# Chunk placement in the X and Y buffers: all the slack moved to X, alternate blocks stored in mirrored order, and the T-phase matmul order rearranged

A Trainium2 kernel in raw Bass, reviewed for correctness before it was run.

## The reference

~~~python
import numpy as np
import jax
import jax.numpy as jnp
def _softmax(x, axis=-1):
    return jax.nn.softmax(x, axis=axis)
def _gelu(x):
    return jax.nn.gelu(x, approximate=True)
def _silu(x):
    return jax.nn.silu(x)
def _sigmoid(x):
    return jax.nn.sigmoid(x)
def _layernorm(x, axis=-1, eps=1e-05):
    m = jnp.mean(x, axis=axis, keepdims=True)
    v = jnp.var(x, axis=axis, keepdims=True)
    return (x - m) / jnp.sqrt(v + eps)
def _scatter_add(tgt, idx, src, axis=0):
    return tgt.at[idx].add(src)
def _segment_sum(src, seg, n):
    return jax.ops.segment_sum(src, seg, n)
kernel_name = 'mk_conv_seq_d2_conv_nchw16_r2_a29974'
def setup_inputs(seed: int=0):
    np.random.seed(seed)
    _w = jnp.asarray
    def _rec_inputs():
        import jax
        import jax.numpy as jnp
        _gk = jax.random.key(seed)
        x = -7.109e-05 + 0.9999 * jax.random.normal(jax.random.fold_in(_gk, 1), (1, 16, 1024, 1024), jnp.float32)
        return x
    x = _rec_inputs()
    def _L0_conv_setup():
        import jax, jax.numpy as jnp
        import numpy as np
        B, H, T, S = (1, 16, 1024, 1024)
        G, I = (1, 2)
        M = H // G
        key = jax.random.key(seed)
        ks = jax.random.split(key, 8)
        scale = 0.02
        return {'inputs': jax.random.normal(ks[0], (B, H, T, S), dtype=jnp.float32), 'w': jax.random.normal(ks[1], (G, M, M), dtype=jnp.float32) * scale, 'qw1': jax.random.normal(ks[2], (B, T, G, I, M), dtype=jnp.float32) * scale, 'qw2': jax.random.normal(ks[3], (B, T, G, I, M), dtype=jnp.float32) * scale, 'kw1': jax.random.normal(ks[4], (B, S, G, I, M), dtype=jnp.float32) * scale, 'kw2': jax.random.normal(ks[5], (B, S, G, I, M), dtype=jnp.float32) * scale, 'qdd': jax.random.normal(ks[6], (B, T, G, M), dtype=jnp.float32) * scale, 'kdd': jax.random.normal(ks[7], (B, S, G, M), dtype=jnp.float32) * scale}
    _L0_conv_all = _L0_conv_setup()
    _L0_conv_in = {k: v for k, v in _L0_conv_all.items() if k in ('w', 'qw1', 'qw2', 'kw1', 'kw2', 'qdd', 'kdd')}
    del _L0_conv_all
    def _L1_conv_setup():
        import jax, jax.numpy as jnp
        import numpy as np
        B, H, T, S = (1, 16, 1024, 1024)
        G, I = (1, 2)
        M = H // G
        key = jax.random.key(seed)
        ks = jax.random.split(key, 8)
        scale = 0.02
        return {'inputs': jax.random.normal(ks[0], (B, H, T, S), dtype=jnp.float32), 'w': jax.random.normal(ks[1], (G, M, M), dtype=jnp.float32) * scale, 'qw1': jax.random.normal(ks[2], (B, T, G, I, M), dtype=jnp.float32) * scale, 'qw2': jax.random.normal(ks[3], (B, T, G, I, M), dtype=jnp.float32) * scale, 'kw1': jax.random.normal(ks[4], (B, S, G, I, M), dtype=jnp.float32) * scale, 'kw2': jax.random.normal(ks[5], (B, S, G, I, M), dtype=jnp.float32) * scale, 'qdd': jax.random.normal(ks[6], (B, T, G, M), dtype=jnp.float32) * scale, 'kdd': jax.random.normal(ks[7], (B, S, G, M), dtype=jnp.float32) * scale}
    _L1_conv_all = _L1_conv_setup()
    _L1_conv_in = {k: v for k, v in _L1_conv_all.items() if k in ('w', 'qw1', 'qw2', 'kw1', 'kw2', 'qdd', 'kdd')}
    del _L1_conv_all
    return {'x': x, 'L0_conv_w': _L0_conv_in['w'], 'L0_conv_qw1': _L0_conv_in['qw1'], 'L0_conv_qw2': _L0_conv_in['qw2'], 'L0_conv_kw1': _L0_conv_in['kw1'], 'L0_conv_kw2': _L0_conv_in['kw2'], 'L0_conv_qdd': _L0_conv_in['qdd'], 'L0_conv_kdd': _L0_conv_in['kdd'], 'L1_conv_w': _L1_conv_in['w'], 'L1_conv_qw1': _L1_conv_in['qw1'], 'L1_conv_qw2': _L1_conv_in['qw2'], 'L1_conv_kw1': _L1_conv_in['kw1'], 'L1_conv_kw2': _L1_conv_in['kw2'], 'L1_conv_qdd': _L1_conv_in['qdd'], 'L1_conv_kdd': _L1_conv_in['kdd']}
def reference(x, L0_conv_w, L0_conv_qw1, L0_conv_qw2, L0_conv_kw1, L0_conv_kw2, L0_conv_qdd, L0_conv_kdd, L1_conv_w, L1_conv_qw1, L1_conv_qw2, L1_conv_kw1, L1_conv_kw2, L1_conv_qdd, L1_conv_kdd):
    import jax
    import jax.numpy as jnp
    def _L0_conv_ref(inputs, w, qw1, qw2, kw1, kw2, qdd, kdd):
        import jax, jax.numpy as jnp
        import numpy as np
        B, H, T, S = (1, 16, 1024, 1024)
        G, I = (1, 2)
        M = H // G
        b, h, t, s = inputs.shape
        x = inputs.reshape(b, G, h // G, t, s)
        wI = w + jnp.eye(w.shape[-1], dtype=w.dtype)
        ret = jnp.einsum('BGMTS,GMN->BGNTS', x, wI)
        hq = jnp.einsum('BGMTS,BTGIM->BGITS', x, qw1)
        ret = ret + jnp.einsum('BGITS,BTGIM->BGMTS', hq, qw2)
        hk = jnp.einsum('BGMTS,BSGIM->BGITS', x, kw1)
        ret = ret + jnp.einsum('BGITS,BSGIM->BGMTS', hk, kw2)
        ret = ret + x * qdd.transpose(0, 2, 3, 1)[:, :, :, :, None]
        ret = ret + x * kdd.transpose(0, 2, 3, 1)[:, :, :, None, :]
        return ret.reshape(b, h, t, s)
    def _L1_conv_ref(inputs, w, qw1, qw2, kw1, kw2, qdd, kdd):
        import jax, jax.numpy as jnp
        import numpy as np
        B, H, T, S = (1, 16, 1024, 1024)
        G, I = (1, 2)
        M = H // G
        b, h, t, s = inputs.shape
        x = inputs.reshape(b, G, h // G, t, s)
        wI = w + jnp.eye(w.shape[-1], dtype=w.dtype)
        ret = jnp.einsum('BGMTS,GMN->BGNTS', x, wI)
        hq = jnp.einsum('BGMTS,BTGIM->BGITS', x, qw1)
        ret = ret + jnp.einsum('BGITS,BTGIM->BGMTS', hq, qw2)
        hk = jnp.einsum('BGMTS,BSGIM->BGITS', x, kw1)
        ret = ret + jnp.einsum('BGITS,BSGIM->BGMTS', hk, kw2)
        ret = ret + x * qdd.transpose(0, 2, 3, 1)[:, :, :, :, None]
        ret = ret + x * kdd.transpose(0, 2, 3, 1)[:, :, :, None, :]
        return ret.reshape(b, h, t, s)
    def _gn(v, G=8, eps=1e-05):
        B_, C_, H_, W_ = v.shape
        g = v.reshape(B_, G, C_ // G, H_, W_)
        m = jnp.mean(g, axis=(2, 3, 4), keepdims=True)
        s = jnp.var(g, axis=(2, 3, 4), keepdims=True)
        return ((g - m) / jnp.sqrt(s + eps)).reshape(v.shape)
    def _ln_c(v, eps=1e-06):
        m = jnp.mean(v, axis=1, keepdims=True)
        s = jnp.var(v, axis=1, keepdims=True)
        return (v - m) / jnp.sqrt(s + eps)
    def _ln_t(v, eps=1e-05):
        m = jnp.mean(v, axis=-1, keepdims=True)
        s = jnp.var(v, axis=-1, keepdims=True)
        return (v - m) / jnp.sqrt(s + eps)
    def _to_tokens(v):
        B_, C_, H_, W_ = v.shape
        return v.reshape(B_, C_, H_ * W_).transpose(0, 2, 1)
    def _from_tokens(t, like):
        B_, C_, H_, W_ = like.shape
        return t.transpose(0, 2, 1).reshape(B_, C_, H_, W_)
    x = _L0_conv_ref(x, L0_conv_w, L0_conv_qw1, L0_conv_qw2, L0_conv_kw1, L0_conv_kw2, L0_conv_qdd, L0_conv_kdd)
    x = _L1_conv_ref(x, L1_conv_w, L1_conv_qw1, L1_conv_qw2, L1_conv_kw1, L1_conv_kw2, L1_conv_qdd, L1_conv_kdd)
    return x
_drawn_inputs = setup_inputs
def setup_inputs(seed=0):
    import zlib
    import numpy as np
    out = dict(_drawn_inputs(seed))
    spreads = {}
    factors = {'L0_conv_qw1': 8.0,
     'L0_conv_qw2': 8.0,
     'L0_conv_kw1': 8.0,
     'L0_conv_kw2': 8.0,
     'L0_conv_qdd': 2.851,
     'L0_conv_kdd': 2.847,
     'L1_conv_qw1': 8.0,
     'L1_conv_qw2': 8.0,
     'L1_conv_kw1': 8.0,
     'L1_conv_kw2': 8.0,
     'L1_conv_qdd': 2.851,
     'L1_conv_kdd': 2.847}
    for name, (base, spread) in spreads.items():
        noise = np.random.default_rng([zlib.crc32(name.encode()), seed]).standard_normal(out[name].shape)
        drawn = base * np.exp(spread * noise) if base else spread * noise
        out[name] = jnp.asarray(drawn.astype(out[name].dtype))
    for name, factor in factors.items():
        out[name] = (out[name] * factor).astype(out[name].dtype)
    return out
~~~

## The kernel before

This version passed the check below.

~~~python
import concourse.bass as bass
from concourse import mybir
from contextlib import ExitStack
P = 128
CH = 16
T, S = 1024, 1024
HALVES = 2
HALF = P // HALVES
PARTS = HALF // CH
EIGHTHS = HALVES * PARTS
COLS = S // EIGHTHS
WIDE = COLS // HALVES
ROWS = 128
BLOCKS = T // ROWS
RANK = 2
LAYERS = 2
PAIR = 2
PAIRS = ROWS // PAIR
CHUNK = 8
CHUNKS = ROWS // CHUNK
CHUNK2 = CHUNK // PAIR
SLACK = 3
NARROW = 4
GROUPS = WIDE // NARROW
INDEX = HALVES * NARROW
FEW = 4
QUADS = CHUNK // FEW
RING = 2
SLOTS = 4
OUT_SLOTS = 4
LAG = 2
SKEW = 2
QUARTERS = 4
QUARTER = COLS // QUARTERS
UNITS = QUARTERS * RANK
SIDE = COLS // 2
FIRST_ROWS = 32
PROD_FIRST = 2
PROD_OPS = 4
PROD_STORE = 11
RT0_FROM = 5
X_AT = (9, 11, 13)
WARM = 12
WHOLE_FIRST = 8
EXTRA = WHOLE_FIRST
PARAMS = 2 * RANK * CH + CH
DMA = 16
FLAT = CHUNK * COLS
BANK = 512
QUAD = FEW * COLS
COPIES = 3
ADDS = 2
def cross_conv_kernel(nc, x, first_rows, row_params, col_left, col_right0, col_right1, w, products, out):
    f32 = mybir.dt.float32
    ALU = mybir.AluOpType
    ACT = mybir.ActivationFunctionType
    ctx = ExitStack()
    with ctx:
        def sb(name, shape):
            return ctx.enter_context(nc.sbuf_tensor(name, shape, f32))
        def sem(name):
            return ctx.enter_context(nc.semaphore(name))
        ALL = PAIRS + SLACK * CHUNK2
        X = sb("X", [P, ALL, COLS, PAIR])
        Y = sb("Y", [P, ALL, COLS, PAIR])
        OUT = sb("OUT", [P, OUT_SLOTS, CHUNK2, COLS, PAIR])
        RT = sb("RT", [P, LAYERS, ROWS, CH])
        RS = sb("RS", [P, LAYERS, COLS, CH])
        WA = sb("WA", [P, SLOTS, BANK])
        WB = sb("WB", [P, SLOTS, BANK])
        PROD = sb("PROD", [P, LAYERS, RANK, CH, CH])
        QP = sb("QP", [P, LAYERS, PARAMS])
        ident = sb("ident", [P, P])
        mask = sb("mask", [P, PARTS])
        mask8 = sb("mask8", [P, EIGHTHS])
        delta = sb("delta", [P, CH])
        later = RT[:, 1].rearrange("q t n -> q (t n)")
        KL = later[:, 0:LAYERS * (RANK + 1) * COLS].rearrange("q (l i s) -> q l i s", l=LAYERS, i=RANK + 1)
        at = LAYERS * (RANK + 1) * COLS
        WI = later[:, at:at + LAYERS * CH].rearrange("q (l n) -> q l n", l=LAYERS)
        at += LAYERS * CH
        QF = later[:, at:at + PARAMS]
        at += PARAMS
        PF = later[:, at:at + RANK * CH * CH].rearrange("q (i c n) -> q i c n", i=RANK, c=CH)
        at += RANK * CH * CH
        sel = later[:, at:at + P]
        KR0 = OUT[0:EIGHTHS, :, :, :, :].rearrange("q a b c d -> q (a b c d)")[:, 0:RANK * COLS * CH]
        KR1 = [buf[:, PAIRS:ALL, :, :].rearrange("q a b c -> q (a b c)")[:, 0:RANK * SIDE * CH]
               .rearrange("q (i s n) -> q i s n", i=RANK, s=SIDE) for buf in (Y, X)]
        PAS = ctx.enter_context(nc.psum_tensor("PA", [P, RING * HALVES, BANK], f32))
        PA = [PAS[:, i] for i in range(RING * HALVES)]
        PBS = ctx.enter_context(nc.psum_tensor("PB", [P, RING * HALVES, BANK], f32))
        PB = [PBS[:, i] for i in range(RING * HALVES)]
        FILLED = PA + PB
        x_loaded = [sem(f"x_loaded{j}") for j in range(CHUNKS)]
        first_loaded = sem("first_loaded")
        left_loaded = sem("left_loaded")
        right_loaded = [sem(f"right_loaded{h}") for h in range(3)]
        q_loaded = sem("q_loaded")
        ident_step = sem("ident_step")
        ident_ready = sem("ident_ready")
        sel_ready = sem("sel_ready")
        mask_ready = sem("mask_ready")
        wi_ready = sem("wi_ready")
        base_ready = sem("base_ready")
        right_full = sem("right_full")
        unit_step = sem("unit_step")
        right_done = sem("right_done")
        rs1_done = sem("rs1_done")
        zeros_ready = sem("zeros_ready")
        warmed = sem("warmed")
        dve_step = sem("dve_step")
        prod_step = sem("prod_step")
        first_prod = sem("first_prod")
        first_stored = sem("first_stored")
        prod_ready = sem("prod_ready")
        prod_stored = sem("prod_stored")
        rt_first = sem("rt_first")
        rt_loaded = [sem(f"rt_loaded{l}") for l in range(LAYERS)]
        wa_ready = sem("wa_ready")
        wb_even = sem("wb_even")
        wb_odd = sem("wb_odd")
        a_full = sem("a_full")
        a_done = sem("a_done")
        b_full = sem("b_full")
        b_done = sem("b_done")
        stored = [sem(f"stored{n}") for n in range(OUT_SLOTS)]
        def first_groups(j):
            return j + min(j, WHOLE_FIRST)
        def t1_groups(k):
            return first_groups(0) if first(k) else (CHUNKS + GROUPS) * k + EXTRA
        def s2_groups(k):
            return (CHUNKS + GROUPS) * k + CHUNKS + EXTRA
        def s1_groups(k):
            return (GROUPS + CHUNKS) * k
        def t2_groups(k):
            return (GROUPS + CHUNKS) * k + GROUPS
        def t1_done(k):
            return COPIES * (CHUNKS + GROUPS) * k
        def s2_done(k):
            return COPIES * (CHUNKS + GROUPS) * k + COPIES * CHUNKS
        def s1_done(k):
            return ADDS * (GROUPS + CHUNKS) * k
        def t2_done(k):
            return ADDS * (GROUPS + CHUNKS) * k + ADDS * GROUPS
        def wb_made(groups):
            return groups // 2
        def even_made(groups):
            return groups // 2 + 1
        def pair_place(k):
            return SLACK * CHUNK2 * (k % 2)
        def pair_at(k, j):
            if j >= SLACK:
                return CHUNK2 * j
            return CHUNK2 * j + PAIRS * (k % 2)
        def t2_chunk(o):
            return (o + SLACK) % CHUNKS
        def first(k):
            return isinstance(k, int) and k == 0
        def block_of(buf, k):
            return buf[:, bass.ds(pair_place(k), PAIRS), :, :]
        def rows_of(buf, k, j):
            return buf[:, bass.ds(pair_at(k, j), CHUNK2), :, :]
        def by_quads(buf):
            return buf.rearrange("q (d j) s f -> q d (j s f)", j=HALVES)
        def mixed(quads, n):
            apart = QUAD // HALVES + (SIDE * PAIR if n == 0 else -SIDE * PAIR)
            return bass.AP(quads.tensor, quads.offset + n * SIDE * PAIR,
                           [list(quads.ap[0]), list(quads.ap[1]), [apart, HALVES], [1, SIDE * PAIR]])
        def row_of(buf, k, j, part, d, e, f):
            return rows_of(buf, k, j)[part, PAIR * d:PAIR * (d + 1), WIDE * e:WIDE * (e + 1), f]
        def column(buf, k, part, i, v):
            return mixed(by_quads(block_of(buf, k))[part], i)[:, :, :, PAIR * v:PAIR * (v + 1)]
        def column_in(bank, v):
            return bank.rearrange("q (d j e) -> q d j e", j=HALVES, e=INDEX)[:, :, :, PAIR * v:PAIR * (v + 1)]
        def row_in(bank, d, f):
            return bank.rearrange("q (d s f) -> q d s f", d=QUADS, f=PAIR)[:, d, :, f]
        def two(banks, slot):
            return banks[:, HALVES * (slot % RING):HALVES * (slot % RING + 1)]
        def spread_quarter(engine, dst, compact, ready):
            shape = [P, CHUNK, PARTS, CH]
            r = compact.unsqueeze(2).broadcast_to(shape)
            m = mask[:, :].unsqueeze(1).unsqueeze(3).broadcast_to(shape)
            engine.tensor_tensor(dst.rearrange("q (t a n) -> q t a n", t=CHUNK, a=PARTS), r, m, ALU.mult
                                 ).then_inc(ready, 1)
        def spread_whole(engine, dst, compact, ready):
            shape = [P, FEW, EIGHTHS, CH]
            r = compact.unsqueeze(2).broadcast_to(shape)
            m = mask8[:, :].unsqueeze(1).unsqueeze(3).broadcast_to(shape)
            engine.tensor_tensor(dst.rearrange("q (t p n) -> q t p n", t=FEW, p=EIGHTHS), r, m, ALU.mult
                                 ).then_inc(ready, 1)
        def s1_weights(engine, g, ready):
            spread_quarter(engine, WB[:, g % SLOTS], RS[:, 0, INDEX * g:INDEX * (g + 1)], ready)
        def t2_weights(engine, o, ready):
            row = CHUNK * t2_chunk(o)
            spread_quarter(engine, WB[:, o % SLOTS], RT[:, 1, row:row + CHUNK], ready)
        block = ctx.enter_context(nc.Block())
        @block.sync
        def _(sp):
            def load_x(k, j):
                sp.dma_start(rows_of(X, k, j).rearrange("q a s c -> q (a s c)"),
                             x[bass.ds(k * CHUNKS + j, 1)].rearrange("b q v -> (b q) v")).then_inc(x_loaded[j], DMA)
            def store(k, o):
                sp.dma_start(out[bass.ds(k * CHUNKS + t2_chunk(o), 1)].rearrange("b q v -> (b q) v"),
                             OUT[:, o % OUT_SLOTS].rearrange("q a s c -> q (a s c)")
                             ).then_inc(stored[o % OUT_SLOTS], DMA)
            def load_right(h, p):
                sp.dma_start(KR1[h][CH * p:CH * (p + 1)].rearrange("q i s n -> q (i s n)"),
                             col_right1[h, p:p + 1].broadcast_to([CH, RANK * SIDE * CH])
                             ).then_inc(right_loaded[1 + h], DMA)
            def load_q(step):
                sp.dma_start(QP[:, :, :].rearrange("q l v -> q (l v)"),
                             row_params[bass.ds(step, 1)].rearrange("b t v -> (b t) v")).then_inc(q_loaded, DMA)
            def store_products(place, src, signal):
                sp.dma_start(products[bass.ds(place, 1)].rearrange("b c t n -> (b t) c n"), src).then_inc(signal, DMA)
            def load_part(place, l, p, first_row, rows, signal):
                sp.dma_start(RT[CH * p:CH * (p + 1), l, first_row:first_row + rows].rearrange("q t n -> q (t n)"),
                             products[bass.ds(place, 1), :, first_row:first_row + rows]
                             .rearrange("b c t n -> (b c) (t n)")).then_inc(signal, DMA)
            def load_rows(place, l, first_row, rows, signal):
                for p in range(EIGHTHS):
                    load_part(place, l, p, first_row, rows, signal)
            def s_phase(k, more):
                sp.wait_ge(prod_stored, DMA * LAYERS * (k + 1))
                if first(k):
                    sp.wait_ge(right_done, UNITS)
                    sp.wait_ge(rs1_done, len(KR1))
                else:
                    sp.wait_ge(wb_even, CHUNKS * (k - 1) + CHUNKS)
                    sp.wait_ge(wb_odd, CHUNKS * (k - 1) + CHUNKS)
                sp.wait_ge(wa_ready, s2_groups(k))
                for g in range(GROUPS):
                    rt1, rt0 = g < EIGHTHS, more and RT0_FROM <= g < RT0_FROM + EIGHTHS
                    slack = more and g in X_AT
                    if g and (rt1 or rt0 or slack):
                        sp.wait_ge(b_done, s1_done(k) + ADDS * g)
                    elif not g and not first(k):
                        sp.wait_ge(b_done, t2_done(k - 1) + ADDS * CHUNKS)
                    if rt1:
                        load_part(LAYERS * k + 1, 1, g, 0, ROWS, rt_loaded[1])
                    if rt0:
                        load_part(LAYERS * k, 0, g - RT0_FROM, 0, ROWS, rt_loaded[0])
                    if slack:
                        load_x(k + 1, X_AT.index(g))
            def t_phase(k, more, params):
                for o in range(CHUNKS):
                    sp.wait_ge(b_done, t2_done(k) + ADDS * (o + 1))
                    store(k, o)
                    if more and o + SLACK < CHUNKS:
                        load_x(k + 1, o + SLACK)
                    if more and o == PROD_STORE:
                        sp.wait_ge(prod_ready, LAYERS * (k + 2))
                        for l in range(LAYERS):
                            store_products(LAYERS * (k + 1) + l, PROD[:, l, 0], prod_stored)
                        if params:
                            load_q(k + 2)
            sp.dma_start(QF, first_rows).then_inc(first_loaded, DMA)
            sp.dma_start(KR0, col_right0).then_inc(right_loaded[0], DMA)
            sp.dma_start(KL.rearrange("q l i s -> q (l i s)"), col_left).then_inc(left_loaded, DMA)
            sp.dma_start(WI.rearrange("q l n -> q (l n)"),
                         w.unsqueeze(0).broadcast_to([EIGHTHS, CH, LAYERS * CH])).then_inc(left_loaded, DMA)
            load_x(0, 0)
            sp.wait_ge(first_prod, 1)
            store_products(BLOCKS * LAYERS, PF[:, 0], first_stored)
            load_x(0, 1)
            sp.wait_ge(first_stored, DMA)
            load_rows(BLOCKS * LAYERS, 0, 0, FIRST_ROWS, rt_first)
            load_x(0, 2)
            load_rows(BLOCKS * LAYERS, 0, FIRST_ROWS, ROWS - FIRST_ROWS, rt_loaded[0])
            load_q(0)
            pieces = [(h, p) for h in range(len(KR1)) for p in range(EIGHTHS)]
            for j in range(SLACK, CHUNKS):
                load_x(0, j)
                for h, p in pieces[2 * (j - SLACK):2 * (j - SLACK) + 2]:
                    load_right(h, p)
            sp.wait_ge(prod_ready, LAYERS)
            for l in range(LAYERS):
                store_products(l, PROD[:, l, 0], prod_stored)
            load_q(1)
            s_phase(0, True)
            t_phase(0, True, True)
            with sp.Fori(1, BLOCKS - 2) as k:
                s_phase(k, True)
                t_phase(k, True, True)
            s_phase(BLOCKS - 2, True)
            t_phase(BLOCKS - 2, True, False)
            s_phase(BLOCKS - 1, False)
            t_phase(BLOCKS - 1, False, False)
            for slot in stored:
                sp.wait_ge(slot, DMA * BLOCKS * CHUNKS // OUT_SLOTS)
        @block.gpsimd
        def _(pool):
            def t1_matrices(k, j):
                pool.wait_ge(rt_loaded[0], DMA * EIGHTHS * (k + 1))
                pool.wait_ge(a_full, t1_groups(k) + j - SLOTS + 1)
                spread_quarter(nc.gpsimd, WA[:, j % SLOTS], RT[:, 0, CHUNK * j:CHUNK * (j + 1)], wa_ready)
            def s2_matrices(k, g):
                pool.wait_ge(a_full, s2_groups(k) + g - SLOTS + 1)
                spread_quarter(nc.gpsimd, WA[:, g % SLOTS], RS[:, 1, INDEX * g:INDEX * (g + 1)], wa_ready)
            def s1_matrices(k, g):
                if not (first(k) and g < SLOTS):
                    pool.wait_ge(b_full, s1_groups(k) + g - SLOTS + 1)
                s1_weights(nc.gpsimd, g, wb_odd)
            def t2_matrices(k, o):
                pool.wait_ge(rt_loaded[1], DMA * EIGHTHS * (k + 1))
                pool.wait_ge(b_full, t2_groups(k) + o - SLOTS + 1)
                t2_weights(nc.gpsimd, o, wb_odd)
            def s_phase(k, more):
                for step in range(GROUPS + LAG):
                    ahead = step + SLOTS
                    if step % 2 and step < GROUPS:
                        if ahead < GROUPS:
                            s1_matrices(k, ahead)
                        else:
                            t2_matrices(k, ahead - GROUPS)
                    ahead = step - LAG + SLOTS
                    if step >= LAG:
                        if ahead < GROUPS:
                            s2_matrices(k, ahead)
                        elif more:
                            t1_matrices(k + 1, ahead - GROUPS)
            def t_phase(k, more):
                for o in range(CHUNKS):
                    ahead = o + SLOTS
                    if o % 2 and ahead < CHUNKS:
                        t2_matrices(k, ahead)
                    elif o % 2 and more:
                        s1_matrices(k + 1, ahead - CHUNKS)
                    if more:
                        if ahead < CHUNKS:
                            t1_matrices(k + 1, ahead)
                        else:
                            s2_matrices(k + 1, ahead - CHUNKS)
            nc.gpsimd.memset(ident[:, :], 0.0).then_inc(ident_step, 1)
            nc.gpsimd.memset(sel, 0.0).then_inc(ident_step, 1)
            pool.wait_ge(ident_step, 2)
            nc.gpsimd.affine_select(out=ident[:, :], in_=ident[:, :], compare_op=ALU.not_equal, fill=1.0,
                                    base=0, pattern=[[-1, P]], channel_multiplier=1).then_inc(ident_ready, 1)
            nc.gpsimd.affine_select(out=sel, in_=sel, compare_op=ALU.not_equal, fill=1.0,
                                    base=0, pattern=[[-1, EIGHTHS], [0, CH]], channel_multiplier=1
                                    ).then_inc(sel_ready, 1)
            pool.wait_ge(mask_ready, 3)
            pool.wait_ge(rt_first, DMA * EIGHTHS)
            pool.wait_ge(warmed, 1)
            for j in range(CHUNKS):
                if CHUNK * j >= FIRST_ROWS:
                    pool.wait_ge(rt_loaded[0], DMA * EIGHTHS)
                for n in range(first_groups(j), first_groups(j + 1)):
                    if n >= SLOTS:
                        pool.wait_ge(a_full, n - SLOTS + 1)
                    if j < WHOLE_FIRST:
                        row = FEW * n
                        spread_whole(nc.gpsimd, WA[:, n % SLOTS], RT[:, 0, row:row + FEW], wa_ready)
                    else:
                        spread_quarter(nc.gpsimd, WA[:, n % SLOTS], RT[:, 0, CHUNK * j:CHUNK * (j + 1)], wa_ready)
            pool.wait_ge(right_done, UNITS)
            pool.wait_ge(rs1_done, len(KR1))
            for g in range(SLOTS):
                if g % 2:
                    s1_matrices(0, g)
                s2_matrices(0, g)
            s_phase(0, True)
            t_phase(0, True)
            with pool.Fori(1, BLOCKS - 1) as k:
                s_phase(k, True)
                t_phase(k, True)
            s_phase(BLOCKS - 1, False)
            t_phase(BLOCKS - 1, False)
        @block.scalar
        def _(act):
            def copy(dst, src):
                nc.scalar.activation(dst, src, ACT.Copy).then_inc(a_done, 1)
            def three_copies(dst, src):
                lower, upper = slice(0, HALF), slice(HALF, P)
                copy(dst[0], src[0])
                copy(dst[1][lower], src[1][upper])
                copy(dst[1][upper], src[1][lower])
            def first_t1_copies(j):
                act.wait_ge(a_full, first_groups(j + 1))
                three_copies([mixed(by_quads(rows_of(Y, 0, j)), i) for i in range(HALVES)],
                             [mixed(two(PAS, j), i) for i in range(HALVES)])
            def t1_copies(k, j):
                act.wait_ge(a_full, first_groups(j + 1) if first(k) else t1_groups(k) + j + 1)
                rows = by_quads(rows_of(Y, k, j)).rearrange("q d (j e s) -> q j e d s", j=HALVES, e=PAIR)
                sums = two(PAS, j).rearrange("q e (d j s) -> q j e d s", d=QUADS, j=HALVES)
                three_copies([rows[:, j] for j in range(HALVES)], [sums[:, j] for j in range(HALVES)])
            def s2_copies(k, g):
                act.wait_ge(a_full, s2_groups(k) + g + 1)
                at = NARROW * g
                columns = by_quads(block_of(X, k)).rearrange("q d (j i s) -> q j i d s", j=HALVES, i=HALVES)
                sums = two(PAS, g).rearrange("q i (d j s) -> q j i d s", j=HALVES, s=INDEX)
                three_copies([columns[:, j, :, :, INDEX * g:INDEX * (g + 1)] for j in range(HALVES)],
                             [sums[:, j] for j in range(HALVES)])
            def base(l):
                for n in range(CH):
                    nc.scalar.activation(RS[:, l, :, n:n + 1].rearrange("q s n -> q (s n)"), KL[:, l, RANK], ACT.Identity,
                                         bias=WI[:, l, n:n + 1], scale=delta[:, n:n + 1]).then_inc(base_ready, 1)
            def block_copies(k, more):
                for g in range(GROUPS):
                    s2_copies(k, g)
                if more:
                    for j in range(CHUNKS):
                        t1_copies(k + 1, j)
            act.wait_ge(wi_ready, LAYERS)
            for l in range(LAYERS):
                base(l)
            for j in range(WHOLE_FIRST):
                first_t1_copies(j)
            for j in range(WHOLE_FIRST, CHUNKS):
                t1_copies(0, j)
            block_copies(0, True)
            with act.Fori(1, BLOCKS - 1) as k:
                block_copies(k, True)
            block_copies(BLOCKS - 1, False)
        @block.vector
        def _(dve):
            step = [0]
            def chained(instruction):
                step[0] += 1
                instruction.then_inc(dve_step, 1)
                dve.wait_ge(dve_step, step[0])
            def masks():
                dve.wait_ge(ident_ready, 1)
                by = ident[:, :].rearrange("q (p c) -> q p c", c=CH)
                nc.vector.tensor_reduce(mask8[:, :], by, mybir.AxisListType.X, ALU.add).then_inc(mask_ready, 1)
                nc.vector.tensor_reduce(delta[:, :], by.rearrange("q p c -> q c p"), mybir.AxisListType.X, ALU.add
                                        ).then_inc(mask_ready, 1)
                dve.wait_ge(mask_ready, 2)
                nc.vector.tensor_tensor(mask[:, :], mask8[:, 0:PARTS], mask8[:, PARTS:EIGHTHS], ALU.add
                                        ).then_inc(mask_ready, 1)
                dve.wait_ge(mask_ready, 3)
            def first_matrices():
                dve.wait_ge(first_loaded, DMA)
                shape = [P, CH, CH]
                q1, q2 = ([QF[:, (RANK * j + i) * CH:(RANK * j + i + 1) * CH] for i in range(RANK)]
                          for j in range(2))
                for i in range(RANK):
                    chained(nc.vector.tensor_tensor(PF[:, i], q1[i].unsqueeze(2).broadcast_to(shape),
                                                    q2[i].unsqueeze(1).broadcast_to(shape), ALU.mult))
                chained(nc.vector.tensor_tensor(PF[:, 0], PF[:, 0], PF[:, 1], ALU.add))
                diagonal = PF[:, 0].rearrange("t c n -> t (c n)")[:, 0:CH * CH:CH + 1]
                nc.vector.tensor_tensor(diagonal, diagonal, QF[:, 2 * RANK * CH:PARAMS], ALU.add
                                        ).then_inc(first_prod, 1)
            def product_op(number, l, n):
                shape = [P, CH, CH]
                prod = PROD[:, l]
                before = (RANK + 1) * (LAYERS * number + l)
                if l == 0 and n == 0:
                    dve.wait_ge(q_loaded, DMA * (number + 1))
                    if not first(number):
                        dve.wait_ge(prod_stored, DMA * LAYERS * number)
                if n < RANK:
                    q1, q2 = (QP[:, l, (RANK * j + n) * CH:(RANK * j + n + 1) * CH] for j in range(2))
                    nc.vector.tensor_tensor(prod[:, n], q1.unsqueeze(2).broadcast_to(shape),
                                            q2.unsqueeze(1).broadcast_to(shape), ALU.mult).then_inc(prod_step, 1)
                elif n == RANK:
                    dve.wait_ge(prod_step, before + RANK)
                    nc.vector.tensor_tensor(prod[:, 0], prod[:, 0], prod[:, 1], ALU.add).then_inc(prod_step, 1)
                else:
                    dve.wait_ge(prod_step, before + RANK + 1)
                    diagonal = prod[:, 0].rearrange("t c n -> t (c n)")[:, 0:CH * CH:CH + 1]
                    nc.vector.tensor_tensor(diagonal, diagonal, QP[:, l, 2 * RANK * CH:PARAMS], ALU.add
                                            ).then_inc(prod_ready, 1)
            def unit_place(u):
                part, i = u // RANK, u % RANK
                return FILLED[u].rearrange("q (s n) -> q s n", n=CH), slice(QUARTER * part, QUARTER * (part + 1)), i
            def unit_product(u):
                bank, part, i = unit_place(u)
                dve.wait_ge(right_full, u + 1)
                nc.vector.tensor_tensor(bank, bank, KL[:, 0, i, part].unsqueeze(2).broadcast_to([P, QUARTER, CH]),
                                        ALU.mult).then_inc(unit_step, 1)
            def unit_sum(u):
                bank, part, i = unit_place(u)
                dve.wait_ge(unit_step, u + 1)
                dve.wait_ge(base_ready, CH)
                dve.wait_ge(right_done, u)
                at = RS[:, 0, part, :]
                nc.vector.tensor_tensor(at, bank, at, ALU.add).then_inc(right_done, 1)
            def columns_of_layer1(h):
                shape = [P, SIDE, CH]
                part = slice(SIDE * h, SIDE * (h + 1))
                dve.wait_ge(right_loaded[1 + h], DMA * EIGHTHS)
                for i in range(RANK):
                    chained(nc.vector.tensor_tensor(KR1[h][:, i], KL[:, 1, i, part].unsqueeze(2).broadcast_to(shape),
                                                    KR1[h][:, i], ALU.mult))
                chained(nc.vector.tensor_tensor(KR1[h][:, 0], KR1[h][:, 0], KR1[h][:, 1], ALU.add))
                dve.wait_ge(base_ready, LAYERS * CH)
                nc.vector.tensor_tensor(RS[:, 1, part, :], KR1[h][:, 0], RS[:, 1, part, :], ALU.add
                                        ).then_inc(rs1_done, 1)
            def add_columns(k, g):
                dve.wait_ge(b_full, s1_groups(k) + g + 1)
                for i in range(HALVES):
                    at = mixed(by_quads(block_of(Y, k)), i)[:, :, :, INDEX * g:INDEX * (g + 1)]
                    sums = two(PBS, g)[:, i].rearrange("q (d j s) -> q d j s", j=HALVES, s=INDEX)
                    nc.vector.tensor_tensor(at, sums, at, ALU.add).then_inc(b_done, 1)
            def add_rows(k, o):
                if not (first(k) and o < OUT_SLOTS):
                    dve.wait_ge(stored[o % OUT_SLOTS], DMA * (CHUNKS // OUT_SLOTS * k + o // OUT_SLOTS))
                results = by_quads(OUT[:, o % OUT_SLOTS]).rearrange("q d (j e s) -> q e d j s", j=HALVES, e=PAIR)
                for e in range(PAIR):
                    sums = two(PBS, o)[:, e].rearrange("q (d j s) -> q d j s", d=QUADS, j=HALVES)
                    nc.vector.tensor_tensor(results[:, e], sums, mixed(by_quads(rows_of(X, k, t2_chunk(o))), e), ALU.add
                                            ).then_inc(b_done, 1)
            def s_phase(k):
                dve.wait_ge(a_done, s2_done(k))
                for g in range(GROUPS):
                    add_columns(k, g)
                    ahead = g + SLOTS
                    if g % 2 == 0 and ahead < GROUPS:
                        s1_weights(nc.vector, ahead, wb_even)
                    elif g % 2 == 0:
                        dve.wait_ge(rt_loaded[1], DMA * EIGHTHS * (k + 1))
                        t2_weights(nc.vector, ahead - GROUPS, wb_even)
            def t_phase(k, more):
                dve.wait_ge(a_done, t1_done(k + 1))
                for o in range(CHUNKS):
                    dve.wait_ge(b_full, t2_groups(k) + o + 1)
                    ahead = o + SLOTS
                    if o % 2 == 0 and ahead < CHUNKS:
                        t2_weights(nc.vector, ahead, wb_even)
                    elif o % 2 == 0 and more:
                        s1_weights(nc.vector, ahead - CHUNKS, wb_even)
                    add_rows(k, o)
                    n = o - PROD_FIRST
                    if more and 0 <= n < LAYERS * PROD_OPS:
                        product_op(k + 1, n // PROD_OPS, n % PROD_OPS)
            nc.vector.memset(WA[:, 0, 0:2 * P], 0.0).then_inc(zeros_ready, 1)
            masks()
            first_matrices()
            dve.wait_ge(left_loaded, 2 * DMA)
            for l in range(LAYERS):
                nc.vector.tensor_tensor(WI[:, l, :], WI[:, l, :], delta[:, :], ALU.add).then_inc(wi_ready, 1)
            for u in range(RING * HALVES):
                unit_product(u)
            for u in range(UNITS):
                unit_sum(u)
                if RING * HALVES + u < UNITS:
                    unit_product(RING * HALVES + u)
            dve.wait_ge(right_done, UNITS)
            for g in range(0, SLOTS, 2):
                s1_weights(nc.vector, g, wb_even)
            columns_of_layer1(0)
            for n in range(LAYERS * PROD_OPS):
                product_op(0, n // PROD_OPS, n % PROD_OPS)
            columns_of_layer1(1)
            s_phase(0)
            t_phase(0, True)
            with dve.Fori(1, BLOCKS - 1) as k:
                s_phase(k)
                t_phase(k, True)
            s_phase(BLOCKS - 1)
            t_phase(BLOCKS - 1, False)
        @block.tensor
        def _(pe):
            def part(h):
                return slice(HALF * h, HALF * (h + 1))
            def matrix(weights, h, i):
                return weights[part(h), HALF * i:HALF * (i + 1)]
            def fill(u):
                nc.tensor.matmul(FILLED[u], sel[0:EIGHTHS], KR0[:, BANK * u:BANK * (u + 1)],
                                 start=True, stop=True).then_inc(right_full, 1)
            def warm_up():
                pe.wait_ge(zeros_ready, 1)
                for turn in range(WARM):
                    last = nc.tensor.matmul(PB[RING * HALVES - 1][:, 0:P], WA[:, 0, 0:P], WA[:, 0, P:2 * P],
                                            start=True, stop=True)
                last.then_inc(warmed, 1)
            def first_t1(j):
                pe.wait_ge(x_loaded[j], DMA)
                if j >= RING:
                    pe.wait_ge(a_done, COPIES * (j - RING + 1))
                else:
                    pe.wait_ge(right_done, HALVES * (j + 1))
                for d in range(QUADS):
                    n = first_groups(j) + d
                    pe.wait_ge(wa_ready, n + 1)
                    for r in range(FEW):
                        e, f = r // PAIR, r % PAIR
                        bank = two(PAS, j)[:, d].rearrange("q (j e s f) -> q e f j s", j=HALVES, e=PAIR, f=PAIR)
                        last = nc.tensor.matmul(bank[:, e, f], WA[:, n % SLOTS, P * r:P * (r + 1)],
                                                row_of(X, 0, j, slice(0, P), d, e, f), start=True, stop=True)
                    last.then_inc(a_full, 1)
            def rows_pass(weights, banks, buf, k, j):
                for turn in range(CHUNK // PAIR):
                    d, f = turn // PAIR, turn % PAIR
                    for h in range(HALVES):
                        for e in range(PAIR):
                            last = nc.tensor.matmul(row_in(banks[part(h ^ e), e], d, f),
                                                    matrix(weights, h, FEW * d + PAIR * e + f),
                                                    row_of(buf, k, j, part(h), d, e, f), start=True, stop=True)
                return last
            def columns_pass(weights, banks, buf, k, g):
                for turn in range(NARROW):
                    for h in range(HALVES):
                        for i in range(HALVES):
                            v = turn ^ (SKEW * i)
                            last = nc.tensor.matmul(column_in(banks[part(h ^ i), i], v), matrix(weights, h, NARROW * i + v),
                                                    column(buf, k, part(h), i, NARROW * g + v), start=True, stop=True)
                return last
            def t1(k, j):
                pe.wait_ge(x_loaded[j], DMA * (k + 1))
                n = t1_groups(k) + j if k else first_groups(j)
                pe.wait_ge(wa_ready, n + 1)
                pe.wait_ge(a_done, t1_done(k) + COPIES * (j - RING + 1))
                rows_pass(WA[:, n % SLOTS], two(PAS, j), X, k, j).then_inc(a_full, 1)
            def s1(k, g):
                if g % 2:
                    pe.wait_ge(wb_odd, wb_made(s1_groups(k) + g) + 1)
                else:
                    pe.wait_ge(wb_even, even_made(s1_groups(k) + g))
                if k or g >= RING:
                    pe.wait_ge(b_done, s1_done(k) + ADDS * (g - RING + 1))
                elif g == 0:
                    pe.wait_ge(right_done, UNITS)
                columns_pass(WB[:, g % SLOTS], two(PBS, g), X, k, g).then_inc(b_full, 1)
            def s2(k, g):
                pe.wait_ge(wa_ready, s2_groups(k) + g + 1)
                pe.wait_ge(a_done, s2_done(k) + COPIES * (g - RING + 1))
                pe.wait_ge(b_done, s1_done(k) + ADDS * (g + 1))
                columns_pass(WA[:, g % SLOTS], two(PAS, g), Y, k, g).then_inc(a_full, 1)
            def t2(k, o):
                if o % 2:
                    pe.wait_ge(wb_odd, wb_made(t2_groups(k) + o) + 1)
                else:
                    pe.wait_ge(wb_even, even_made(t2_groups(k) + o))
                pe.wait_ge(b_done, t2_done(k) + ADDS * max(0, o - RING + 1))
                rows_pass(WB[:, o % SLOTS], two(PBS, o), Y, k, t2_chunk(o)).then_inc(b_full, 1)
            warm_up()
            pe.wait_ge(sel_ready, 1)
            pe.wait_ge(right_loaded[0], DMA)
            for u in range(UNITS):
                fill(u)
            for j in range(WHOLE_FIRST):
                first_t1(j)
            for j in range(WHOLE_FIRST, CHUNKS):
                t1(0, j)
            for k in range(BLOCKS):
                for g in range(GROUPS + LAG):
                    if g < GROUPS:
                        s1(k, g)
                    if g >= LAG:
                        s2(k, g - LAG)
                    if g >= GROUPS:
                        t2(k, g - GROUPS)
                for o in range(CHUNKS):
                    if o >= LAG:
                        t2(k, o)
                    if k < BLOCKS - 1:
                        t1(k + 1, o)
def kernel(**inputs):
    import numpy as _np
    import concourse.bacc as _bacc
    from concourse import mybir as _mybir
    from concourse.bass_utils import run_bass_kernel_spmd as _run
    nc = _bacc.Bacc("TRN2", target_bir_lowering=False, num_devices=1, dynamic_dma_scratch_size=1024)
    par = {n: [_np.asarray(inputs[f"L{l}_conv_{n}"]) for l in range(LAYERS)]
           for n in ('w', 'qw1', 'qw2', 'qdd', 'kw1', 'kw2', 'kdd')}
    xs = _np.asarray(inputs['x']).reshape(CH, BLOCKS, CHUNKS, QUADS, PAIR, PAIR, HALVES, PARTS, HALVES, WIDE
                                          ).transpose(1, 2, 6, 7, 0, 3, 8, 4, 9, 5)
    xs = _np.stack([_np.stack([xs[:, :, :, :, :, :, e ^ j, e] for e in range(PAIR)], axis=6) for j in range(HALVES)],
                   axis=6)
    rows = [_np.concatenate([par['qw1'][l].reshape(T, RANK * CH), par['qw2'][l].reshape(T, RANK * CH),
                             par['qdd'][l].reshape(T, CH)], axis=1).reshape(BLOCKS, ROWS, PARAMS)
            for l in range(LAYERS)]
    following = _np.concatenate([rows[0][1:], _np.zeros_like(rows[0][:1])], axis=0)
    steps = _np.stack([following, rows[1]], axis=2)
    def columns(values, l):
        v = values.reshape((HALVES, PARTS, HALVES, GROUPS, NARROW) + values.shape[1:])
        v = v.transpose((0, 1, 3, 2, 4) + tuple(range(5, v.ndim)))
        return v if l == 0 else _np.stack([v[:, :, :, 0], v[::-1, :, :, 1]], axis=3)
    left, right = [], []
    for l in range(LAYERS):
        k1 = columns(par['kw1'][l].reshape(S, RANK, CH), l).reshape(HALVES, PARTS, COLS, RANK, CH)
        kd = columns(par['kdd'][l].reshape(S, 1, CH), l).reshape(HALVES, PARTS, COLS, 1, CH)
        left.append(_np.concatenate([k1, kd], axis=3).transpose(0, 1, 4, 3, 2))
        right.append(columns(par['kw2'][l].reshape(S, RANK, CH), l))
    left = _np.stack(left, axis=3)
    right0 = right[0].reshape(EIGHTHS, QUARTERS, QUARTER, RANK, CH).transpose(0, 1, 3, 2, 4)
    right1 = right[1].reshape(EIGHTHS, 2, SIDE, RANK, CH).transpose(1, 0, 3, 2, 4)
    weights = _np.stack([par['w'][l].reshape(CH, CH) for l in range(LAYERS)], axis=1)
    arrays = {"in_x_dram": xs.reshape(BLOCKS * CHUNKS, P, FLAT),
              "in_first_dram": rows[0][0],
              "in_rows_dram": steps.reshape(BLOCKS, ROWS, LAYERS * PARAMS),
              "in_left_dram": left.reshape(P, LAYERS * (RANK + 1) * COLS),
              "in_right0_dram": right0.reshape(EIGHTHS, RANK * COLS * CH),
              "in_right1_dram": right1.reshape(2, EIGHTHS, RANK * SIDE * CH),
              "in_w_dram": weights.reshape(CH, LAYERS * CH)}
    arrays = {name: _np.ascontiguousarray(a) for name, a in arrays.items()}
    aps = {name: nc.dram_tensor(name, a.shape, _mybir.dt.from_np(a.dtype), kind="ExternalInput").ap()
           for name, a in arrays.items()}
    products = nc.dram_tensor("products", (BLOCKS * LAYERS + 1, CH, ROWS, CH), _mybir.dt.float32).ap()
    out = nc.dram_tensor("out_0_dram", (BLOCKS * CHUNKS, P, FLAT), _mybir.dt.float32, kind="ExternalOutput").ap()
    cross_conv_kernel(nc, aps["in_x_dram"], aps["in_first_dram"], aps["in_rows_dram"], aps["in_left_dram"],
                      aps["in_right0_dram"], aps["in_right1_dram"], aps["in_w_dram"], products, out)
    r = _run(nc, [arrays], core_ids=[0])
    got = _np.asarray(r.results[0]["out_0_dram"]).reshape(BLOCKS, CHUNKS, HALVES, PARTS, CH, QUADS, HALVES, PAIR, WIDE,
                                                          PAIR)
    y = _np.empty((CH, BLOCKS, CHUNKS, QUADS, PAIR, PAIR, HALVES, PARTS, HALVES, WIDE), got.dtype)
    for p in range(HALVES):
        for j in range(HALVES):
            for e in range(PAIR):
                y[:, :, :, :, e, :, p ^ j, :, e ^ j] = got[:, :, p, :, :, :, j, e].transpose(3, 0, 1, 4, 6, 2, 5)
    return _np.ascontiguousarray(y.reshape(1, CH, T, S))
~~~

## The change

The change gives all the spare SBUF to X, so that six chunks of the next block can be prefetched during the column phase instead of three, while Y shrinks to exactly one block. Odd blocks are laid out in mirrored chunk order and the second row pass walks chunks from last to first. Each place it frees is then the place the next block's chunk needs. The tensor queue now issues `t1(k + 1, j)` ahead of `t2(k, j + LAG)`, and the layer-1 column factors that used to sit in the slack of both buffers now sit side by side behind X.

~~~diff
--- before.py
+++ after.py
@@ -18,9 +18,9 @@
 PAIRS = ROWS // PAIR
 CHUNK = 8
 CHUNKS = ROWS // CHUNK
 CHUNK2 = CHUNK // PAIR
-SLACK = 3
+SLACK = 6
 NARROW = 4
 GROUPS = WIDE // NARROW
 INDEX = HALVES * NARROW
 FEW = 4
@@ -38,9 +38,10 @@
 PROD_FIRST = 2
 PROD_OPS = 4
 PROD_STORE = 11
 RT0_FROM = 5
-X_AT = (9, 11, 13)
+FIRST_X = 3
+X_AT = (3, 5, 7, 9, 11, 13)
 WARM = 12
 WHOLE_FIRST = 8
 EXTRA = WHOLE_FIRST
 PARAMS = 2 * RANK * CH + CH
@@ -61,9 +62,9 @@
         def sem(name):
             return ctx.enter_context(nc.semaphore(name))
         ALL = PAIRS + SLACK * CHUNK2
         X = sb("X", [P, ALL, COLS, PAIR])
-        Y = sb("Y", [P, ALL, COLS, PAIR])
+        Y = sb("Y", [P, PAIRS, COLS, PAIR])
         OUT = sb("OUT", [P, OUT_SLOTS, CHUNK2, COLS, PAIR])
         RT = sb("RT", [P, LAYERS, ROWS, CH])
         RS = sb("RS", [P, LAYERS, COLS, CH])
         WA = sb("WA", [P, SLOTS, BANK])
@@ -84,10 +85,11 @@
         PF = later[:, at:at + RANK * CH * CH].rearrange("q (i c n) -> q i c n", i=RANK, c=CH)
         at += RANK * CH * CH
         sel = later[:, at:at + P]
         KR0 = OUT[0:EIGHTHS, :, :, :, :].rearrange("q a b c d -> q (a b c d)")[:, 0:RANK * COLS * CH]
-        KR1 = [buf[:, PAIRS:ALL, :, :].rearrange("q a b c -> q (a b c)")[:, 0:RANK * SIDE * CH]
-               .rearrange("q (i s n) -> q i s n", i=RANK, s=SIDE) for buf in (Y, X)]
+        behind = X[:, PAIRS:ALL, :, :].rearrange("q a b c -> q (a b c)")
+        KR1 = [behind[:, RANK * SIDE * CH * h:RANK * SIDE * CH * (h + 1)].rearrange("q (i s n) -> q i s n", i=RANK, s=SIDE)
+               for h in range(2)]
         PAS = ctx.enter_context(nc.psum_tensor("PA", [P, RING * HALVES, BANK], f32))
         PA = [PAS[:, i] for i in range(RING * HALVES)]
         PBS = ctx.enter_context(nc.psum_tensor("PB", [P, RING * HALVES, BANK], f32))
         PB = [PBS[:, i] for i in range(RING * HALVES)]
@@ -146,22 +148,21 @@
         def wb_made(groups):
             return groups // 2
         def even_made(groups):
             return groups // 2 + 1
-        def pair_place(k):
-            return SLACK * CHUNK2 * (k % 2)
-        def pair_at(k, j):
-            if j >= SLACK:
-                return CHUNK2 * j
-            return CHUNK2 * j + PAIRS * (k % 2)
+        def block_at(buf, k):
+            return SLACK * CHUNK2 * (k % 2) if buf is X else 0
+        def pair_at(buf, k, j):
+            mirrored = CHUNKS - 1 - 2 * j + (SLACK if buf is X else 0)
+            return CHUNK2 * j + CHUNK2 * mirrored * (k % 2)
         def t2_chunk(o):
-            return (o + SLACK) % CHUNKS
+            return CHUNKS - 1 - o
         def first(k):
             return isinstance(k, int) and k == 0
         def block_of(buf, k):
-            return buf[:, bass.ds(pair_place(k), PAIRS), :, :]
+            return buf[:, bass.ds(block_at(buf, k), PAIRS), :, :]
         def rows_of(buf, k, j):
-            return buf[:, bass.ds(pair_at(k, j), CHUNK2), :, :]
+            return buf[:, bass.ds(pair_at(buf, k, j), CHUNK2), :, :]
         def by_quads(buf):
             return buf.rearrange("q (d j) s f -> q d (j s f)", j=HALVES)
         def mixed(quads, n):
             apart = QUAD // HALVES + (SIDE * PAIR if n == 0 else -SIDE * PAIR)
@@ -268,11 +269,11 @@
             load_x(0, 2)
             load_rows(BLOCKS * LAYERS, 0, FIRST_ROWS, ROWS - FIRST_ROWS, rt_loaded[0])
             load_q(0)
             pieces = [(h, p) for h in range(len(KR1)) for p in range(EIGHTHS)]
-            for j in range(SLACK, CHUNKS):
+            for j in range(FIRST_X, CHUNKS):
                 load_x(0, j)
-                for h, p in pieces[2 * (j - SLACK):2 * (j - SLACK) + 2]:
+                for h, p in pieces[2 * (j - FIRST_X):2 * (j - FIRST_X) + 2]:
                     load_right(h, p)
             sp.wait_ge(prod_ready, LAYERS)
             for l in range(LAYERS):
                 store_products(l, PROD[:, l, 0], prod_stored)
@@ -641,13 +642,13 @@
                     if g >= LAG:
                         s2(k, g - LAG)
                     if g >= GROUPS:
                         t2(k, g - GROUPS)
-                for o in range(CHUNKS):
-                    if o >= LAG:
-                        t2(k, o)
+                for j in range(CHUNKS):
                     if k < BLOCKS - 1:
-                        t1(k + 1, o)
+                        t1(k + 1, j)
+                    if j + LAG < CHUNKS:
+                        t2(k, j + LAG)
 def kernel(**inputs):
     import numpy as _np
     import concourse.bacc as _bacc
     from concourse import mybir as _mybir
~~~

## The check

The check is the build for the chip, then a run in the instruction-level simulator with its race detector on. The run must end, and the outputs must be finite and agree with the reference within bounds. The ways it can end:

A. it passes
B. a data race: two accesses to the same memory (SBUF, PSUM or DRAM) that nothing orders, a PSUM bank conflict among them
C. a semaphore race: a wait that different increments can meet, or an increment or clear that is not ordered with a wait and can change what the wait sees
D. deadlock or hang: instructions wait on each other for ever, whether the build finds the cycle, the simulator stops, or the run times out
E. NaN or inf turns up in an output or on the way
F. wrong values: finite, but they differ from the reference by more than the check allows
G. a read of memory that was never written or still holds another tile's data, or an access out of bounds
H. the build refuses the kernel: no space, an operand or instruction that the hardware rules do not allow, or a check of the builder such as low-precision accumulation
I. the chip stops the program with an error

## The review, before the run

**Space.** X grows from 76 to 88 pairs of 1 KiB and Y shrinks from 76 to 64. The sum stays at 152 KiB per partition, so the kernel fits as before. `KR1` needs 2 × 2048 floats and `behind` holds 24 × 256 = 6144.

**Placement.** With `pair_at`, X chunk j sits at place j in even blocks and 21−j in odd ones. Y chunk j sits at j or 15−j. `block_at` puts odd X at place 6, so a chunk's relative place is 15−j in both buffers. The column passes, `add_columns` and `s2_copies` therefore pair the same rows. Order inside a chunk is unchanged and the base of 24 pairs is even, so quads stay whole. Weights, store index and X/Y rows all go through `t2_chunk(o)`, which is 15−o.

**X reuse.**
- For k even, `load_x(k + 1, j)` with j<6 goes to places 21..16, outside block k. Those places last held chunks 0..5 of block k−1. Their final readers, `add_rows(k−1, 10..15)`, are covered by the `b_done` waits of the previous `t_phase` on the sync queue.
- For j≥6 the load is issued after `t2_done(k) + ADDS * (o + 1)` with o=j−6. The target is place 21−j, which holds chunk 21−j = `t2_chunk(j−6)`.
- For k odd the target is place j, which holds chunk 21−j again. Both parities match.

**KR1 against the prefetch.** `KR1` occupies places 16..19. `load_x(1, 0)` comes after `sp.wait_ge(rs1_done, len(KR1))`. The 16 pieces are still all loaded, since `FIRST_X` gives 13 × 2 slots.

**Y reuse, the tightest place.** `t1_copies(k + 1, j)` overwrites exactly the place that `t2(k, j)` read: 15−j for k even, j for k odd. The loads no longer order this, because `x_loaded[j]` only proves `t2(k, j−6)`. What remains is tensor-queue order: t2(0), t2(1), t1(0), t2(2), t1(1), t2(3), and so on. `t2(k, j)` is always issued before `t1(k + 1, j)`, and ACT waits for the latter's `a_full`. The Trainium skill, "TensorE: Matmul & The Clock Gate", says matmuls start and finish in program order. The passing version already relied on this, because only the last matmul of each pass increments. The `s2` reads of Y are all issued before `t1(k + 1, 0)` too.

**Counts and deadlock.** The order of `a_full` increments (s2, t1) and of `b_full` increments (s1, t2) is unchanged, so slot numbers and thresholds hold.
- t1(j) needs a weight that Pool makes at o=j−4, which needs t1(j−4) and, for odd j, t2(j−4).
- Odd t2(j+2) needs Pool's o=j−2 trip, hence t2(j−2) and t1(j−3). All of these precede it on the tensor queue.
- The tail t2(15), t1(14), t1(15) needs weights from o=10 and o=11. `s1_matrices(k+1, 3)` then waits on t2(15), which is already issued.
- `X_AT` has six entries, all below 16. The T-phase loads end at o=9, before the `prod_ready` wait at o=11.

**PSUM.** t1 uses PA and t2 uses PB. The ring waits on `a_done` and `b_done` are untouched. Adjacent t1(14) and t1(15) use different ring slots.

**Uninitialised reads.** Each X chunk is waited on by t1 before any column pass. All 16 places of Y are written before `s_phase`. Nothing refers to Y's old slack.

**Numerics.** The same products and sums are formed; only chunk order changes.

**Least trust.** In looped blocks `CHUNK2 * mirrored * (k % 2)` now has a negative factor, −36 for X and −60 for Y at j=15. Every chunk's offset is now a run-time one, where chunks ≥3 were static. The results stay in range (X 24..60, Y 0..60 at j=15), and expressions with `k % 2` already lowered. A negative multiplier is new here and could upset a builder check. The second doubt is whether the race detector credits tensor-queue order for Y.

A 82%, B 6%, C 1%, D 2%, E 0.5%, F 3%, G 1.5%, H 3.5%, I 0.5%

Forecast: A.

## The result

The version passed the check.

## An earlier try

An earlier version of this change deadlocked:

~~~text
DeadlockException: Deadlock detected!
simulate(): machine quiescent with 19 timeline(s) still parked — deadlock:
  core 0 I-113: parked on SemWait { wait: SyncWait { sync_type: semaphore, id: 143, ant_name: Some("wa_ready"), wait_mode: sem_ge_imm, wait_value: Some(24), wait_reg: None }, receive_overhead_ns: 0 }
  core 0 I-1429: parked on SemWait { wait: SyncWait { sync_type: semaphore, id: 146, ant_name: Some("a_full"), wait_mode: sem_ge_imm, wait_value: Some(8), wait_reg: None }, receive_overhead_ns: 8 }
  core 0 I-1430: parked on DeviceAcquire { device: Engine { engine: Activation, component: WAIT_STAGE }, role: OTHER, parts: DeviceParts { mask: 65535, mode: 0 } }
  core 0 I-1431: parked on DeviceAcquire { device: Engine { engine: Activation, component: WAIT_STAGE }, role: OTHER, parts: DeviceParts { mask: 65535, mode: 0 } }
  core 0 I-1433: parked on DeviceAcquire { device: Engine { engine: Activation, component: WAIT_STAGE }, role: OTHER, parts: DeviceParts { mask: 65535, mode: 0 } }
  core 0 I-1434: parked on DeviceAcquire { device: Engine { engine: Activation, component: WAIT_STAGE }, role: OTHER, parts: DeviceParts { mask: 65535, mode: 0 } }
[cut]
~~~

From that version to this one:

~~~diff
--- before.py
+++ after.py
@@ -39,6 +39,7 @@
 PROD_OPS = 4
 PROD_STORE = 11
 RT0_FROM = 5
+FIRST_X = 3
 X_AT = (3, 5, 7, 9, 11, 13)
 WARM = 12
 WHOLE_FIRST = 8
@@ -269,9 +270,9 @@
             load_rows(BLOCKS * LAYERS, 0, FIRST_ROWS, ROWS - FIRST_ROWS, rt_loaded[0])
             load_q(0)
             pieces = [(h, p) for h in range(len(KR1)) for p in range(EIGHTHS)]
-            for j in range(SLACK, CHUNKS):
+            for j in range(FIRST_X, CHUNKS):
                 load_x(0, j)
-                for h, p in pieces[2 * (j - SLACK):2 * (j - SLACK) + 2]:
+                for h, p in pieces[2 * (j - FIRST_X):2 * (j - FIRST_X) + 2]:
                     load_right(h, p)
             sp.wait_ge(prod_ready, LAYERS)
             for l in range(LAYERS):
~~~

## Which parts matter

Each of these was run through the same check:

- the change without its part at lines 22 to 22 (from `SLACK = 3`) of the kernel before: was refused by the build ("IndexError: slice (Some(2048), Some(4096), None) for dimension 1 is out of range [0, 3072] for [128, 3072] /   line 694, in kernel: cross_conv_kernel(nc, aps["in_x_dram"], aps["in_first_dram"], aps["in_rows_dram"], aps["in_left_dram"], /   line 90, in cross_conv_kernel: KR1 = [behind[:, RANK * SIDE * CH * h:RANK * SIDE * CH * (h + 1)].rearrange("q (i s n) -> q i s n", i=RANK, s=SIDE)")
- the change without its part at lines 65 to 89 (from `Y = sb("Y", [P, ALL, COLS, PAIR])`) of the kernel before: was refused by the build ("AssertionError: ran out of SBUF while allocating tensor RS (dt.float32[128, 2, 128, 16]); need 16384B, have 15200B (base=214144, top=229344) /   line 693, in kernel: cross_conv_kernel(nc, aps["in_x_dram"], aps["in_first_dram"], aps["in_rows_dram"], aps["in_left_dram"], /   line 69, in cross_conv_kernel: RS = sb("RS", [P, LAYERS, COLS, CH])")

## Why

**Loading block 0.** The earlier try decides this place. There the sync queue issued `load_x(0, 0)`, `load_x(0, 1)` and `load_x(0, 2)`, then ran `for j in range(SLACK, CHUNKS)` with SLACK at 6. Chunks 3, 4 and 5 of block 0 were never loaded.

The printed wait values fit this:
- `first_t1` for chunks 0 to 2 gives two `a_full` increments each, six in all. The scalar engine then parks on `a_full` >= 8, which is `first_groups(4)`.
- Pool can make group n = 9 but needs `a_full` >= 7 for n = 10, so `wa_ready` stops at 10.
- The sync queue waits for `s2_groups(0)` = 16 + 8 = 24. The tensor queue's `t1(0, 15)` also waits for 24, but it cannot have reached that line while `a_full` is below 8.

On the sync queue, `sp.wait_ge(wa_ready, s2_groups(k))` stands before the next load that raises `x_loaded[3]`, `load_x(1, 3)` at g = 9. So the tensor queue waits at `pe.wait_ge(x_loaded[j], DMA)` for a load behind sync's wait. Sync waits for weights, and Pool waits for the tensor queue. The tensor queue's own line is not among those printed; its place follows from the code.

`FIRST_X = 3` makes the loop cover chunks 3 to 15. All 16 `KR1` pieces were issued even from 6, so counting pieces does not expose the gap.

**Space.** X takes 88 KiB per partition and Y 64 KiB, 152 KiB in all as before. Without the Y and `KR1` part, Y is 88 KiB too, and the build ran out of SBUF at `RS`. With SLACK left at 3, `behind` has 12 × 256 = 3072 floats, and the slice 2048 to 4096 was refused. Both halves of `KR1` need 4096 and now have 6144.

**X reuse.** Chunk j sits at place j in even blocks and 21 − j in odd ones. For j >= 6 the target of `load_x(k + 1, j)` holds chunk 21 − j of block k. That is `t2_chunk(j - 6)`, so the wait `t2_done(k) + ADDS * (o + 1)` with o = j − 6 covers its last reader, `add_rows`. For j < 6 the target lies outside block k and, for k >= 1, was last read in block k − 1. A `t2_chunk` still rotating by SLACK would free chunk 6 first while the load overwrote chunk 15 (not run).

**KR1 against prefetch.** `KR1` covers places 16 to 19 behind X. `load_x(1, 2)` to `load_x(1, 5)` write there, and all of them follow `sp.wait_ge(rs1_done, len(KR1))`.

**Y reuse.** `t1_copies(k + 1, j)` writes the place `t2(k, j)` read. The tensor queue issues `t2(k, j)` in trip j − 2, or before the loop for j < 2, and `t1(k + 1, j)` in trip j. The copies wait for `a_full` from that t1. Y is the moving operand, read by the matmul itself. The Trainium skill, in "TensorE: Matmul & The Clock Gate", says matmuls start and finish in program order. A t1 moved ahead of its own t2 would let the copy overwrite Y before it is read (not run).

**What is not settled.** No run isolates the tensor loop's new order. By the code the old order also puts `t2(k, j)` before `t1(k + 1, j)`, so the reorder does not look needed for correctness (not run). No run isolates the mirrored placement either. The pass shows that the build took the negative multiplier of `k % 2`.

## On a chip

The Y reuse rests on matmuls starting and finishing in issue order, which the Trainium skill states of the chip ("TensorE: Matmul & The Clock Gate"), so by that page it should carry over. No chip run is shown, so values on hardware and any gain from the deeper prefetch remain open.

## The review in hindsight

The review was right. Its closest argument was the Y paragraph: it saw that `x_loaded[j]` only proves `t2(k, j−6)` and rested the order on the tensor queue, with `t2(k, j)` issued before `t1(k + 1, j)`. The X placement was closed for both parities with 21 − j, and the numbers in the space paragraph agree with both runs that left a part out.

One check was thin. On the first block's loop it says the "16 pieces are still all loaded, since `FIRST_X` gives 13 × 2 slots". That counts the `KR1` pieces and never says that `load_x(0, j)` reaches every chunk from 0 to 15. The earlier try fails exactly there, and its loop from 6 still issued all 16 pieces. The line "Each X chunk is waited on by t1" assumes a load behind every wait. The three literal loads plus `range(FIRST_X, CHUNKS)` give 3 + 13 = 16, which would have closed it.

The negative multiplier was named as the place of least trust. The build accepted it.

## What to carry to other kernels

When a constant that sets buffer slack or prefetch depth changes, find every loop that uses it for another purpose, such as the start of a prologue. Count that each semaphore waited on per chunk gets its increment in the first block, not only in the steady state. When the slack also hosts borrowed scratch, recompute both the total space and the size of the region the scratch is cut from.
